# A change to a kernel

A Trainium2 kernel in raw Bass. Each change is traced through the code before it is run; then its result is given, and at the end why.

## The inputs

The reference program's inputs, by name, type and shape:

~~~text
x: float32 [2, 512, 128]
cond_1024: float32 [2, 128]
L0_cond_wi: float32 [128, 128]
L0_cond_ni: float32 [128]
L0_cond_wf: float32 [128, 128]
L0_cond_nf: float32 [128]
L0_cond_wg: float32 [128, 128]
L0_cond_ng: float32 [128]
L0_cond_wo: float32 [128, 128]
L0_cond_no_: float32 [128]
L0_cond_gn: float32 [128]
L0_cond_wm1: float32 [1024, 128]
L0_cond_nm1: float32 [128]
L0_cond_wm2: float32 [128, 512]
L0_cond_nm2: float32 [512]
L0_cond_wa0: float32 [128, 128]
L0_cond_na0: float32 [128]
L0_cond_wa1: float32 [1152, 128]
L0_cond_na1: float32 [128]
L0_cond_wa2: float32 [128, 576]
L0_cond_na2: float32 [576]
L0_cond_wa3: float32 [768, 128]
L0_cond_ba3: float32 [768]
L0_cond_na3: float32 [128]
L0_cond_wr: float32 [768]
L0_cond_wa4: float32 [768, 768]
L0_cond_ba4: float32 [768]
L0_cond_na4: float32 [768]
L1_cond_Wqkv: float32 [128, 384]
L1_cond_Wproj: float32 [128, 128]
L1_cond_bproj: float32 [128]
L1_cond_W1: float32 [128, 512]
L1_cond_b1: float32 [512]
L1_cond_W2: float32 [512, 128]
L1_cond_b2: float32 [128]
L1_cond_g1: float32 [128]
L1_cond_be1: float32 [128]
L1_cond_g2: float32 [128]
L1_cond_be2: float32 [128]
L1_cond_Wada: float32 [128, 768]
L1_cond_bada: float32 [768]
~~~

## The kernel

This version passes the check below. Parts that the changes do not touch are left out, as marked.

~~~python
from contextlib import ExitStack
import numpy as np
import concourse.bass as bass
import concourse.mybir as mybir
FP32 = mybir.dt.float32
BF16 = mybir.dt.bfloat16
ALU = mybir.AluOpType
ACT = mybir.ActivationFunctionType
AX = mybir.AxisListType
P = 128
B = 2
L = 512
D = 128
NT = L // P
H = 16
HD = D // H
MLP = 4 * D
ADA = 576
ADAC = -(-ADA // P)
OUT6 = 6 * D
OC = OUT6 // P
MAGIC = 12582912.0
CLIP = 1e-5
BF16_ONES = 1.0 + 2.0 ** -9 - 2.0 ** -16
BIG = -1e30
def _spans(*items):
    at, out = 0, {}
    for name, width in items:
        out[name] = (at, at + width)
        at += width
    return out, at
CW, CW_N = _spans(("wa0", D), ("wa1", 2 * ADA), ("wa2", ADAC * D), ("wa3", OUT6))
MW, MW_N = _spans(("wi", D), ("wf", D), ("wg", D), ("wo", D), ("wm1", 2 * MLP), ("wm2", MLP))
LW, LW_N = _spans(("Wada", OUT6), ("Wqkv", 3 * D), ("Wproj", D), ("W1", MLP), ("W2", MLP), ("Wqk0", 2 * D))
CR, CR_N = _spans(("c", D), ("na0", D), ("na1", D), ("na2", ADAC * P), ("na3", D), ("sel", 2 * P))
BR, BR_N = _spans(("ni", D), ("nf", D), ("ng", D), ("gn", D), ("no", D), ("nm1", D), ("nm2", MLP),
                  ("ba4", OUT6), ("bproj", D), ("b2", D))
CC, CC_N = _spans(("cT", B), ("g", 2), ("be", 2), ("b1", 4), ("bada", 4),
                  ("ba3", OC), ("wr", OC), ("na4", OC))
R1, R1_N = _spans(("bgate", 2 * D))
KC, KC_N = _spans(("ident", P), ("pickLo", P), ("pickHi", P), ("maskQlo", P), ("maskQhi", P // 2),
                  ("maskKlo", P // 2), ("maskKhi", P), ("count", 16), ("kone", 1))
W4_ROUND = (0, 1, 2, 5)
W4_STEPS = (3, 4)
MAIN = ["wi", "wf", "wg", "wo", "wm1", "wm2"]
WCOL = {n: i for i, n in enumerate(["wa0", "wa1", "wa2", "wa3", "wi", "wf", "wg", "wo", "wm1", "wm2", "wa4"])}
WCOUNT = {"wa0": D * D, "wa1": 2 * ADA * D, "wa2": D * ADA, "wa3": OUT6 * D, "wi": D * D, "wf": D * D,
          "wg": D * D, "wo": D * D, "wm1": 2 * MLP * D, "wm2": D * MLP, "wa4": OUT6 * OUT6}
Q_PART = [0, 0, 0, 1, 2, 1]
K_PART = [1, 2, 0, 0, 0, 1]
SROWS = HD * len(Q_PART)
XROWS = SROWS + 3
ROWS = P // 2
HG = 4
NG = H // HG
HH = H // 2
PICKED = 2
HP = 2 * PICKED
QK_SCALE = (HD ** -0.5, 1.0)
S_ITEMS = [(0, 0, 2), (0, 2, 2), (1, 0, 2), (1, 2, 2)] + [(qt, j, 1) for qt in (2, 3) for j in (0, 2, 1, 3)]
N_GROUPS = B * NG
MAXIMA_AT = 3
def _rotation():
    order = []
    for n in range(N_GROUPS + 1):
        for i in range(len(S_ITEMS)):
            if n < N_GROUPS:
                order.append((n, i))
            if i == MAXIMA_AT and n >= 1:
                order.append((n - 1, "maxima"))
    return order
USES = _rotation()
NUMBER = {what: k for k, what in enumerate(USES)}
SCORES = [sum(i != "maxima" for _, i in USES[:k + 1]) for k in range(len(USES))]
S_BANKS = (4, 5, 7)
ATT_BANKS = (7, 2)
PROJ_BANKS = (4, 3)
XHAT_BANKS = (5, 6)
W1_BANKS = ((7, 4, 5, 0), (2, 3, 0, 2))
W2_BANKS = (1, 4)
E_OLD = {1: 3, 5: 4}
E_NEW = {7: 0, 9: 1, 11: 2}
PV_AT = {6: (0, 1, 3), 10: (2,)}
PV_SLOTS = {0: 2, 1: 4, 3: 4, 2: 5}
SEMAPHORES = [
    "atT_pe", "atT_ready", "at_pe", "attn_ready", "biased", "c_gate", "c_mean", "c_sq", "c_sum", "c_mx", "c_mxb", "s3_pe", "c_mm", "c_q", "c_root", "c_row",
    "c_scale", "c_ssq", "c_tr", "c_xq", "consts_set", "dve_seq", "fT_pe", "fT_ready", "g_ready",
    "gate_pe", "gated", "gelu_ready", "h_ready", "half_ready", "hrow_pe", "inv_ready", "ld_bcast", "ld_col",
    "ld_const", "ld_l1", "ld_mainw", "ld_rows", "ld_x", "ln_bias", "ln_root", "xhat_mid", "ln_var", "low_ready", "m_dq", "m_mean", "m_mm",
    "m_q", "m_q_act", "m_root", "m_ssq", "m_tr", "m_xq", "main_magic", "main_ready", "main_rounded", "masks_ready",
    "minv_ready", "mod_copied", "mod_pe", "mod_ready", "mx_ready", "niT_pe", "ni_ready", "nm_copied", "nm_hi", "nm_left", "nm_mid", "nm_ready", "o_ready",
    "p_ready", "par_ready", "part0", "part1", "part2", "pr_pe", "prod_ready", "pv_pe", "pv_ready", "qk_pe",
    "rest_ready", "picks_init", "picks_ready", "picked_pe", "picked_act", "picked_dve", "s_pe", "s_used", "sg_ready", "sig_ready", "silu_c", "st_pe", "stack_init", "stored", "ug_ready",
    "uhT_pe", "uh_raw", "uh_ready", "uh_ready_act", "v_ones", "v_pe", "v_ready", "w1_pe", "w2_pe", "w4_magic", "w4_ready",
    "w4_rounded", "wm1_pe", "wm2_pe", "wsum_ready", "wtot_pe", "x2_ready", "xh_ready", "xh_ready_dve", "xhatT_pe",
    "xhat_ready", "xmT_ready", "y_ready",
]
def build(nc, x, cond_w, wa4, cond_rows, main_w, l1_w, bcast_rows, cols, rows1, consts, out):
    with ExitStack() as ctx:
        def allocator(stack):
            return lambda name, shape, dt=FP32: stack.enter_context(nc.sbuf_tensor(name, shape, dt))
        ps = ctx.enter_context(nc.psum_tensor("ps", [P, 8 * 512], FP32))
        def bank(i, n=1):
            return ps[:, i * 512:(i + n) * 512]
        sb = allocator(ctx)
        k_f = sb("k_f", [P, KC_N])
        k_b = sb("k_b", [P, KC_N], BF16)
        ones = sb("ones", [P, P])
        unused = sb("unused", [P, 3])
        mhalf = sb("mhalf", [P, 8])
        lw = sb("lw", [P, LW_N])
# ... lines 112 to 129 left out
        QS = [sb(f"QS{b}", [P, HH, L], BF16) for b in range(B)]
        KS = [sb(f"KS{b}", [P, HH, L], BF16) for b in range(B)]
# ... lines 132 to 153 left out
        wsum = mt("wsum", [P, 16])
        wmean = mt("wmean", [P, 16])
        whalf = mt("whalf", [P, 2, 16])
        wraw = mt("wraw", [P, 16])
        winv = mt("winv", [P, 16])
        modraw = mt("modraw", [P, 4 * B])
        gates = mt("gates", [P, 2, B, D])
# ... lines 161 to 164 left out
        cwq = ct("cwq", [P, CW_N], BF16)
        w4 = ct("w4", [P, OC, OUT6])
        w4q = ct("w4q", [P, OC, OUT6], BF16)
        cu = ct("cu", [B, OUT6])
        cq = ct("cq", [B, OUT6])
        cy = ct("cy", [B, OUT6])
        cg = ct("cg", [B, OUT6])
        yc = ct("yc", [P, OC, B])
        gc = ct("gc", [P, OC, B])
        uc = ct("uc", [P, OC, B])
        sqc = ct("sqc", [P, 2, OC, B])
        colv = ct("colv", [P, 12, B])
        cxq = ct("cxq", [P, OC, B], BF16)
        cs = ct("cs", [B, 6, 8])
        dq4 = ct("dq4", [P, B])
# ... lines 180 to 196 left out
        PT = [sb("PT0", [P, 5, 1024])]
# ... lines 198 to 202 left out
        S = {n: ctx.enter_context(nc.semaphore(n)) for n in SEMAPHORES}
        ld_cw = [ctx.enter_context(nc.semaphore(f"ld_cw{i}")) for i in range(4)]
        q_stacked, k_stacked, nm_stacked = ([ctx.enter_context(nc.semaphore(f"{n}_stacked{i}")) for i in range(2)]
                                            for n in ("q", "k", "nm"))
        ld_w4 = [ctx.enter_context(nc.semaphore(f"ld_w4{i}")) for i in range(2)]
        ident = k_f[:, slice(*KC["ident"])]
        ident_b = k_b[:, slice(*KC["ident"])]
        def k_of(name, rows):
            return k_b[rows, slice(*KC[name])]
        def half_rows(j, n=ROWS):
            first = j // 2 * ROWS
            return slice(first, first + n)
        def slot_head(g, j):
            return g * 2 + j % 2
        def tok(t, n=D):
            return slice(t * n, (t + 1) * n)
        def tiles(b):
            return slice(b * NT, (b + 1) * NT)
        def over_tiles(v):
            return v.unsqueeze(1).to_broadcast([P, NT, v.shape[-1]])
        def brow_of(name):
            return brow[:, slice(*BR[name])]
        def crow_of(name, n=None):
            a, z = CR[name]
            return crow[:, a:z if n is None else a + n]
        def par_of(b, i):
            return over_tiles(par[:, b, i * D:(i + 1) * D])
        def cs_of(k, i, j=1):
            return cs[:, k, i:i + j]
        def mean_of(name, p=P):
            return wmean[0:p, WCOL[name]:WCOL[name] + 1]
        def weights(name, c=None):
            a, z = (CW if name in CW else MW)[name]
            n = {"wa2": D, "wm2": D}.get(name, z - a)
            return (cwq if name in CW else mwq)[:, a + (c or 0) * n:a + (c or 0) * n + n]
        COND = [(D, 1, "na0", "wa0", D, 0), (D, 1, "na1", "wa1", 2 * ADA, 1), (ADA, ADAC, "na2", "wa2", D, 0),
                (D, 1, "na3", "wa3", OUT6, 1), (OUT6, OC, "na4", "wa4", OUT6, 0)]
        V3, M_RMS, R_RMS, S_NA, M_NA, R_NA, MX_P, MX, GUARD, STEP, INV, S_RMS = range(12)
        def colv_of(i):
            return colv[:, i, :]
        def over_chunks(v):
            return v.unsqueeze(1).to_broadcast([P, OC, B])
        def ccol_of(name):
            return ccol[:, slice(*CC[name])]
        block = ctx.enter_context(nc.Block())
        def stack_parts(queue, b, i, wanted=range(3)):
            stack, parts, done = ((QS[b], Q_PART, q_stacked[b]), (KS[b], K_PART, k_stacked[b]))[i]
            skip = HP if b == 0 else 0
            for want in wanted:
                queue.wait_ge((S["part0"], S["part1"], S["part2"])[want], 2 * b + i + 1)
                for slot in [s for s, p in enumerate(parts) if p == want]:
                    for half in range(2):
                        first = half * ROWS + slot * HD
                        queue.dma_start(stack[first:first + HD, skip:, :],
                                        part[b][i][want][half * ROWS + skip * HD:(half + 1) * ROWS, :]
                                        ).then_inc(done, 16)
        @block.sync
        def _(sp):
            sp.dma_start(crow[:, :], cond_rows).then_inc(S["ld_rows"], 16)
            for i, name in enumerate(("wa0", "wa1", "wa2", "wa3")):
                sp.dma_start(cw[:, slice(*CW[name])], cond_w[:, slice(*CW[name])]).then_inc(ld_cw[i], 16)
                if i == 0:
                    sp.dma_start(k_f[:, :], consts).then_inc(S["ld_const"], 16)
                    sp.dma_start(ccol[:, :], cols).then_inc(S["ld_col"], 16)
            sp.dma_start(xs[:, :, :], x.rearrange("p (t d) -> p t d", d=D)).then_inc(S["ld_x"], 16)
# ... lines 268 to 293 left out
        def _(pool):
# ... lines 295 to 300 left out
            def root(r, v):
                return nc.gpsimd.tensor_tensor(r, v, mhalf[0:v.shape[0], 0:v.shape[-1]], ALU.pow)
            def low(dst, src, name):
                c = WCOL[name]
                nc.gpsimd.tensor_scalar(dst, src, whalf[:, 1, c:c + 1], None, ALU.is_lt).then_inc(S["low_ready"], 1)
            def c_root(n, k):
                pool.wait_ge(S["c_mean"], n + 1)
                root(cs_of(k, 2), cs_of(k, 1)).then_inc(S["c_root"], 1)
            c_root(0, 0)
            nc.gpsimd.memset(picks[:, :, :, :, :].bitcast(FP32), 0.0).then_inc(S["picks_init"], 1)
            c_root(1, 1)
            pool.wait_ge(S["half_ready"], 2)
            for name in ("wa2", "wa3"):
                a, z = CW[name]
                low(cwq[:, a:z], cw[:, a:z], name)
            c_root(2, 2)
            c_root(3, 3)
            pool.wait_ge(S["half_ready"], 3)
            for c in W4_STEPS:
                low(w4q[:, c, :], w4[:, c, :], "wa4")
# ... lines 321 to 383 left out
            def split_maxima(n):
                nm = negmax[n % 2][:, :, :].rearrange("p t (a h) -> p t a h", a=2)
                left = nmrest[:, :, :].rearrange("p t (a h) -> p t a h", a=2)
                pt = nmpart[n % 2]
                pool.wait_ge(S["s_used"], len(S_ITEMS) * (n + 1))
                nc.gpsimd.tensor_copy(pt[:, :, :, 0, :], nm).then_inc(S["nm_hi"], 1)
                pool.wait_ge(S["nm_hi"], n + 1)
# ... lines 391 to 405 left out
        def _(act):
            def magnitudes(src, name, c=0):
                nc.scalar.activation(junk[:, 0:src.shape[-1]], src, ACT.Abs,
                                     accum_out=wsum[:, WCOL[name] + c:WCOL[name] + c + 1]
                                     ).then_inc(S["wsum_ready"], 1)
            def load_table(fn, i):
                nc.scalar.activation(unused[:, i:i + 1], ones[:, 0:1], fn)
# ... lines 413 to 452 left out
            def round4(c):
                nc.scalar.activation(w4[:, c, :], w4[:, c, :], ACT.Copy, bias=MAGIC, scale=winv[:, 10:11]
                                     ).then_inc(S["w4_magic"], 1)
                act.wait_ge(S["w4_magic"], W4_ROUND.index(c) + 1)
                nc.scalar.activation(w4q[:, c, :], w4[:, c, :], ACT.Copy, bias=-MAGIC).then_inc(S["w4_rounded"], 1)
            act.wait_ge(S["inv_ready"], 1)
            round4(W4_ROUND[0])
            round4(W4_ROUND[1])
# ... lines 461 to 471 left out
            for i, name in enumerate(MAIN):
                a, z = MW[name]
                act.wait_ge(S["inv_ready"], 2 if i < 4 else 3)
                nc.scalar.activation(mw[:, a:z], mw[:, a:z], ACT.Copy, bias=MAGIC, scale=winv[:, WCOL[name]:WCOL[name] + 1]
                                     ).then_inc(S["main_magic"], 1)
# ... lines 477 to 485 left out
            def squares(src, b, stage, width=D, ts=range(NT)):
                ring = 4 if width == D else 2
                for t in ts:
                    old = ssqs[0] - (ring - 1 if width == D or ssqs[0] > 4 * B * NT else 0)
                    if old > 0:
                        act.wait_ge(S["m_ssq"], old)
                    at = ssqs[0] % ring * width
                    nc.scalar.activation(junk[:, at:at + width], src(t), ACT.Square,
                                         accum_out=ssq[b][:, stage, t:t + 1]).then_inc(S["m_ssq"], 1)
                    ssqs[0] += 1
            def to_columns(dst, src, n):
                act.wait_ge(S["m_tr"], n + 1)
                nc.scalar.activation(dst, src, ACT.Copy, bias=-MAGIC).then_inc(S["m_xq"], 1)
# ... lines 499 to 501 left out
            def gate(b, j):
                act.wait_ge(S["m_mm"], 3 * b + j + 1)
                act.wait_ge(S["m_dq"], b + 1)
                for t in range(NT):
                    ins = nc.scalar.activation(fg[b][:, j, t, :], bank(4 * b + (3, 0, 1)[j])[:, tok(t)], ACT.Sigmoid,
                                               scale=dq[b][:, j, t:t + 1])
                ins.then_inc(S["sig_ready"], 1)
# ... lines 509 to 539 left out
            def quantise(b, stage, dst):
                act.wait_ge(S["minv_ready"], B * (stage - 1) + b + 1)
                for t in range(NT // 2, NT):
                    nc.scalar.activation(dst[:, t, :], dst[:, t, :], ACT.Copy, bias=MAGIC,
                                         scale=minv[b][:, 0, t:t + 1]
                                         ).then_inc(S["uh_ready_act" if stage == 4 else "m_q_act"], 1)
            for b in range(B):
                quantise(b, 2, u3[b][:, 0, :, :])
            def centre(b, n, done):
                act.wait_ge(S["ln_bias"], n)
                for t in range(b * NT, b * NT + NT):
                    ins = nc.scalar.activation(xhat[:, t, :], xs[:, t, :], ACT.Identity, bias=nbias[:, t:t + 1],
                                               scale=rstd[:, t:t + 1])
                ins.then_inc(done, 1)
# ... lines 554 to 583 left out
            def modulate_columns(b, i):
                act.wait_ge(S["xhatT_pe"], B * i + b + 1)
                src = bank((1, XHAT_BANKS[b])[i])
                nc.scalar.activation(xmT[b][:, :], src, ACT.Identity, bias=scol[:, i, b:b + 1],
                                     scale=gcol[:, i, b:b + 1]).then_inc(S["xmT_ready"], 1)
            def columns_of_attention(b):
                act.wait_ge(S["atT_pe"], b + 1)
                nc.scalar.activation(xmT[b][:, :], bank(ATT_BANKS[b]), ACT.Copy).then_inc(S["atT_ready"], 1)
# ... lines 592 to 595 left out
            def picked(g, low, i, n, bk):
                act.wait_ge(S["picked_pe"], n)
                if i == 0:
                    ins = nc.scalar.activation(QS[0][:, slot_head(g, low), :], bank(bk), ACT.Copy)
                else:
                    ins = nc.scalar.activation(KS[0][:, slot_head(g, low), :], bank(bk), ACT.Identity,
                                               bias=k_f[:, KC["kone"][0]:KC["kone"][1]])
                ins.then_inc(S["picked_act"], 1)
# ... lines 604 to 624 left out
            def exp_slot(n, s):
                if s == 0 and n >= 2:
                    act.wait_ge(S["pv_pe"], n - 1)
                use = 5 * n + s
                act.wait_ge(S["st_pe"], use + 1)
                nc.scalar.activation(PT[n % 2][:, s, :], bank(2 * (use % 2), 2), ACT.Exp
                                     ).then_inc(S["p_ready"], 1)
            def copy_values(n):
                act.wait_ge(S["pv_pe"], n + 1)
                if n >= 2:
                    act.wait_ge(S["at_pe"], n - 1)
                nc.scalar.activation(pvs[n % 2][:, :], bank(6), ACT.Copy).then_inc(S["pv_ready"], 1)
            def copy_maxima(n):
                k = NUMBER[n, "maxima"]
                act.wait_ge(S["s_pe"], k + 1)
                if n >= 2:
                    act.wait_ge(nm_stacked[n % 2], 32 * (n // 2))
                nc.scalar.activation(nmT[n % 2][:, :], bank(S_BANKS[k % 3])[0:3 * HG, 0:L // 2].bitcast(BF16), ACT.Copy
                                     ).then_inc(S["nm_copied"], 1)
# ... lines 644 to 662 left out
            def gelu(b):
                for c in range(MLP // P):
                    act.wait_ge(S["w1_pe"], 4 * b + c + 1)
                    nc.scalar.activation(hid[b][:, c * L:(c + 1) * L], bank(W1_BANKS[b][c]), ACT.Gelu,
                                         bias=ccol[:, CC["b1"][0] + c:CC["b1"][0] + c + 1]
                                         ).then_inc(S["gelu_ready"], 1)
# ... lines 669 to 672 left out
        def _(dve):
            seq = [0]
            def then(ins):
                seq[0] += 1
                ins.then_inc(S["dve_seq"], 1)
                dve.wait_ge(S["dve_seq"], seq[0])
            def later(ins):
                seq[0] += 1
                ins.then_inc(S["dve_seq"], 1)
            def settle():
                dve.wait_ge(S["dve_seq"], seq[0])
            V = nc.vector
            def means(first, n, total, i):
                cols = slice(first, first + n)
                a = KC["count"][0]
                dve.wait_ge(S["wtot_pe"], total)
                if first == 10:
                    then(V.tensor_reduce(wraw[:, cols], bank(7)[:, 10:10 + OC], AX.X, ALU.add))
                src = wraw if first == 10 else bank(7)
                then(V.tensor_tensor(wraw[:, cols], src[:, cols], k_f[:, a + first:a + first + n], ALU.mult))
                V.tensor_scalar(wmean[:, cols], wraw[:, cols], CLIP, None, ALU.max)
                V.tensor_scalar(whalf[:, 0, cols], wraw[:, cols], CLIP, 0.5, ALU.max, ALU.mult)
                V.tensor_scalar(whalf[:, 1, cols], wraw[:, cols], CLIP, -0.5, ALU.max, ALU.mult
                                ).then_inc(S["half_ready"], 1)
                dve.wait_ge(S["half_ready"], i)
            def high(dst, src, name, lows):
                c = WCOL[name]
                if lows:
                    dve.wait_ge(S["low_ready"], lows)
                then(V.scalar_tensor_tensor(dst, src, whalf[:, 0, c:c + 1], dst, ALU.is_gt, ALU.subtract))
            def ternary(dst, src, name):
                c = WCOL[name]
                then(V.tensor_scalar(dst, src, whalf[:, 1, c:c + 1], None, ALU.is_lt))
                high(dst, src, name, 0)
            def clip4(c):
                dve.wait_ge(S["w4_rounded"], W4_ROUND.index(c) + 1)
                then(V.tensor_scalar(w4q[:, c, :], w4q[:, c, :], -1.0, 1.0, ALU.max, ALU.min))
            def high4(c):
                high(w4q[:, c, :], w4[:, c, :], "wa4", 2 + W4_STEPS.index(c) + 1)
            def ln_stats(ts, eps):
                for t in ts:
                    V.bn_stats(bnst[:, t, :], xs[:, t, :]).then_inc(S["dve_seq"], 1)
                    seq[0] += 1
                dve.wait_ge(S["dve_seq"], seq[0])
                for t in ts:
                    V.bn_aggr(bnmv[:, t, :], bnst[:, t, :]).then_inc(S["dve_seq"], 1)
                    seq[0] += 1
                dve.wait_ge(S["dve_seq"], seq[0])
                V.tensor_scalar(veps[:, ts[0]:ts[-1] + 1], bnmv[:, ts[0]:ts[-1] + 1, 1], eps, None, ALU.add
                                ).then_inc(S["ln_var"], 1)
            def ln_apply(ts, n, done=None):
                dve.wait_ge(S["ln_root"], n)
                for t in ts:
                    ins = V.tensor_scalar(xhat[:, t, :], xs[:, t, :], bnmv[:, t, 0:1], rstd[:, t:t + 1],
                                          ALU.subtract, ALU.mult)
                    if done is not None and t == ts[-1]:
                        ins.then_inc(done, 1)
                    elif t == ts[-1]:
                        then(ins)
            def ln_bias(b, n):
                dve.wait_ge(S["ln_root"], n)
                V.scalar_tensor_tensor(nbias[:, tiles(b)], bnmv[:, tiles(b), 0], -1.0, rstd[:, tiles(b)],
                                       ALU.mult, ALU.mult).then_inc(S["ln_bias"], 1)
            def c_mean(k, n, i, eps):
                dve.wait_ge(S["c_ssq"], i)
                V.tensor_scalar(cs_of(k, 1), cs_of(k, 0), 1.0 / n, eps, ALU.mult, ALU.add).then_inc(S["c_mean"], 1)
            def c_quantise(k, i):
                n, chunks, _, w, _, _ = COND[k]
                then(V.tensor_reduce(cs_of(k, 3), cu[:, 0:n], AX.X, ALU.max, apply_absolute_value=True))
                dve.wait_ge(S["c_root"], i)
                then(V.scalar_tensor_tensor(cs_of(k, 4), cs_of(k, 1), CLIP / 127, cs_of(k, 2), ALU.mult, ALU.mult))
                then(V.scalar_tensor_tensor(cs_of(k, 5), cs_of(k, 3), 1.0 / 127, cs_of(k, 4), ALU.mult, ALU.max))
                then(V.reciprocal(cs_of(k, 6), cs_of(k, 5)))
                V.tensor_scalar(cq[:, 0:chunks * P], cu[:, 0:chunks * P], cs_of(k, 6), MAGIC, ALU.mult, ALU.add
                                ).then_inc(S["c_q"], 1)
            def row_done(ins, i):
                ins.then_inc(S["c_row"], 1)
                dve.wait_ge(S["c_row"], i)
            def c_scale(k):
                n, chunks, _, w, _, _ = COND[k]
                V.scalar_tensor_tensor(cs_of(k, 7), cs_of(k, 5), mean_of(w, B), cs_of(k, 2), ALU.mult, ALU.mult
                                       ).then_inc(S["c_scale"], 1)
            def c_columns(k):
                chunks = COND[k][1]
                dve.wait_ge(S["c_tr"], k + 1)
                V.tensor_scalar(cxq[:, 0:chunks, :].rearrange("p c b -> p (c b)"), bank(6)[:, 0:chunks * B],
                                MAGIC, None, ALU.subtract).then_inc(S["c_xq"], 1)
            dve.wait_ge(S["silu_c"], 1)
            dve.wait_ge(S["consts_set"], 3)
# ... lines 762 to 764 left out
            dve.wait_ge(S["ld_const"], 16)
            V.tensor_copy(k_b[:, :], k_f[:, :]).then_inc(S["masks_ready"], 1)
            means(0, 2, 1, 1)
            ternary(weights("wa0"), cw[:, slice(*CW["wa0"])], "wa0")
            c_scale(0)
# ... lines 770 to 772 left out
            dve.wait_ge(S["c_scale"], 1)
            row_done(V.tensor_scalar(cy[:, 0:D], bank(0)[0:B, 0:D], cs_of(0, 7), None, ALU.mult), 1)
            then(V.tensor_tensor(cu[:, 0:D], cy[:, 0:D], crow_of("na1"), ALU.mult))
            c_mean(1, D, 2, 1e-8)
            c_quantise(1, 2)
            c_scale(1)
            c_columns(1)
            means(2, 2, 2, 2)
            dve.wait_ge(S["ld_x"], 16)
            ln_stats(list(range(NT)), 1e-6)
# ... lines 783 to 790 left out
            c_quantise(2, 3)
            c_scale(2)
            c_columns(2)
            high(weights("wa3"), cw[:, slice(*CW["wa3"])], "wa3", 2)
            means(10, 1, 3, 3)
            V.reciprocal(winv[:, 10:11], wmean[:, 10:11]).then_inc(S["inv_ready"], 1)
            dve.wait_ge(S["c_mm"], 3)
            dve.wait_ge(S["c_scale"], 3)
            row_done(V.tensor_scalar(cy[:, 0:D], bank(0)[0:B, 0:D], cs_of(2, 7), None, ALU.mult), 3)
            then(V.tensor_tensor(cu[:, 0:D], cy[:, 0:D], crow_of("na3"), ALU.mult))
            c_mean(3, D, 4, 1e-8)
            c_quantise(3, 4)
            c_scale(3)
            c_columns(3)
            def column_mean(i, total, mean, eps):
                dve.wait_ge(S["c_sum"], i + 1)
                then(V.tensor_reduce(colv_of(total), bank(6)[:, 32 + 16 * i:32 + 16 * i + OC * B]
                                     .rearrange("p (c b) -> p b c", b=B), AX.X, ALU.add))
                V.tensor_scalar(colv_of(mean), colv_of(total), 1.0 / OUT6, eps, ALU.mult, ALU.add
                                ).then_inc(S["c_mean"], 1)
            dve.wait_ge(S["s3_pe"], 1)
            then(V.tensor_copy(colv_of(V3), bank(0)[:, 256:256 + B]))
            dve.wait_ge(S["c_mm"], 4)
            for b in range(B):
                ins = V.scalar_tensor_tensor(yc[:, :, b], bank(1)[:, 0:OC * B].rearrange("p (c b) -> p c b", b=B)[:, :, b],
                                             colv[:, V3, b:b + 1], ccol_of("ba3"), ALU.mult, ALU.add)
            then(ins)
            V.tensor_tensor(sqc[:, 0, :, :], yc[:, :, :], yc[:, :, :], ALU.mult).then_inc(S["c_sq"], 1)
            clip4(0)
            clip4(1)
            column_mean(0, S_RMS, M_RMS, 1e-6)
            high4(3)
            dve.wait_ge(S["c_root"], 5)
            then(V.tensor_tensor(gc[:, :, :], yc[:, :, :], over_chunks(colv_of(R_RMS)), ALU.mult))
            then(V.tensor_tensor(gc[:, :, :], gc[:, :, :], ccol_of("wr").unsqueeze(2).to_broadcast([P, OC, B]), ALU.mult))
            V.tensor_tensor(sqc[:, 1, :, :], gc[:, :, :], gc[:, :, :], ALU.mult).then_inc(S["c_sq"], 1)
            then(V.tensor_tensor(uc[:, :, :], gc[:, :, :], ccol_of("na4").unsqueeze(2).to_broadcast([P, OC, B]), ALU.mult))
            V.tensor_reduce(colv_of(MX_P), uc[:, :, :].rearrange("p c b -> p b c"), AX.X, ALU.max,
                            apply_absolute_value=True).then_inc(S["c_mx"], 1)
            column_mean(1, S_NA, M_NA, 1e-8)
            dve.wait_ge(S["c_mxb"], 1)
            later(V.tensor_reduce(colv_of(MX), bank(5)[:, 0:B * P].rearrange("p (b n) -> p b n", b=B), AX.X, ALU.max))
            means(4, 4, 4, 4)
            V.reciprocal(winv[:, 4:8], wmean[:, 4:8]).then_inc(S["inv_ready"], 1)
            dve.wait_ge(S["c_root"], 6)
            settle()
            then(V.scalar_tensor_tensor(colv_of(GUARD), colv_of(M_NA), CLIP / 127, colv_of(R_NA), ALU.mult, ALU.mult))
            then(V.scalar_tensor_tensor(colv_of(STEP), colv_of(MX), 1.0 / 127, colv_of(GUARD), ALU.mult, ALU.max))
            then(V.reciprocal(colv_of(INV), colv_of(STEP)))
            then(V.tensor_tensor(uc[:, :, :], uc[:, :, :], over_chunks(colv_of(INV)), ALU.mult))
            then(V.tensor_scalar(uc[:, :, :], uc[:, :, :], MAGIC, None, ALU.add))
            V.tensor_scalar(cxq[:, :, :], uc[:, :, :], MAGIC, None, ALU.subtract).then_inc(S["c_xq"], 1)
            high4(4)
            clip4(2)
            clip4(5)
            V.tensor_scalar(unused[:, 2:3], k_f[:, 0:1], 0.0, None, ALU.mult).then_inc(S["w4_ready"], 1)
            then(V.scalar_tensor_tensor(dq4[:, :], colv_of(STEP), mean_of("wa4"), colv_of(R_NA), ALU.mult, ALU.mult))
            means(8, 2, 5, 5)
            V.reciprocal(winv[:, 8:10], wmean[:, 8:10]).then_inc(S["inv_ready"], 1)
            ln_stats(list(range(NT, B * NT)), 1e-6)
            ln_apply(list(range(NT)), 1)
            dve.wait_ge(S["ld_bcast"], 16)
            def parameters(b):
                dve.wait_ge(S["c_mm"], 5 + b)
                V.scalar_tensor_tensor(par[:, b, :], bank(2 * b, 2)[:, 0:OUT6], dq4[:, b:b + 1], brow_of("ba4"),
                                       ALU.mult, ALU.add).then_inc(S["par_ready"], 1)
                dve.wait_ge(S["par_ready"], b + 1)
            def modulate(b, i):
                then(V.scalar_tensor_tensor(mx[b][:, :, :], par_of(b, i + 1), 1.0, xhat[:, tiles(b), :],
                                            ALU.add, ALU.mult))
                V.tensor_tensor(mx[b][:, :, :], mx[b][:, :, :], par_of(b, i), ALU.add).then_inc(S["mx_ready"], 1)
            def m_mean(b, stage, width=D, eps=1e-8):
                dve.wait_ge(S["m_ssq"], (B * stage + b + 1) * NT if width == D else B * NT * (stage + 1) - (B - 1 - b))
                V.tensor_scalar(vms[b][:, stage, :], ssq[b][:, stage, :], 1.0 / width, eps, ALU.mult, ALU.add
                                ).then_inc(S["m_mean"], 1)
            def m_steps(b, stage):
                n = 3 if stage == 0 else 1
                dve.wait_ge(S["m_root"], B * stage + b + 1)
                then(V.scalar_tensor_tensor(guard[b][:, :], vms[b][:, stage, :], CLIP / 127, rms[b][:, stage, :],
                                            ALU.mult, ALU.mult))
                then(V.scalar_tensor_tensor(stepq[b][:, 0:n, :], amax[b][:, 0:n, :], 1.0 / 127,
                                            guard[b][:, :].unsqueeze(1).to_broadcast([P, n, NT]),
                                            ALU.mult, ALU.max))
                ins = V.reciprocal(minv[b][:, 0:n, :], stepq[b][:, 0:n, :])
                n = B * (0, 0, 1, 2, 3)[stage] + b + 1
                ins.then_inc(S["minv_ready"], 1)
                dve.wait_ge(S["minv_ready"], n)
            def m_scales(b, stage, names):
                for j, name in enumerate(names):
                    ins = V.scalar_tensor_tensor(dq[b][:, j, :], stepq[b][:, j, :], mean_of(name), rms[b][:, stage, :],
                                                 ALU.mult, ALU.mult)
                ins.then_inc(S["m_dq"], 1)
                return ins
            def m_quantise(b, j, ts=range(NT)):
                for t in ts:
                    ins = V.tensor_scalar(u3[b][:, j, t, :], u3[b][:, j, t, :], minv[b][:, j, t:t + 1], MAGIC,
                                          ALU.mult, ALU.add)
                ins.then_inc(S["m_q"], 1)
# ... lines 889 to 893 left out
            def main_clip(first, end):
                cols = slice(MW[MAIN[first]][0], MW[MAIN[end - 1]][1])
                dve.wait_ge(S["main_rounded"], end)
                V.tensor_scalar(mwq[:, cols], mwq[:, cols], -1.0, 1.0, ALU.max, ALU.min).then_inc(S["main_ready"], 1)
            main_clip(0, 4)
            for b in range(B):
# ... lines 900 to 904 left out
                dve.wait_ge(S["ug_ready"], b + 1)
                then(V.tensor_reduce(amax[b][:, :, :], u3[b][:, :, :, :], AX.X, ALU.max, apply_absolute_value=True))
                m_steps(b, 0)
                m_quantise(b, 0)
# ... lines 909 to 920 left out
            def silu(b, j):
                for t in range(NT):
                    ins = V.scalar_tensor_tensor(fg[b][:, j, t, :], bank(4 * b + (3, 0, 1)[j])[:, tok(t)],
                                                 dq[b][:, j, t:t + 1], fg[b][:, j, t, :], ALU.mult, ALU.mult)
                then(ins)
# ... lines 926 to 951 left out
            for b in range(B):
                m_mean(b, 2)
                if b == 0:
                    dve.wait_ge(S["ug_ready"], B + 1)
                later(V.tensor_reduce(amax[b][:, 0, :], u3[b][:, 0, :, :], AX.X, ALU.max, apply_absolute_value=True))
            settle()
            for b in range(B):
                m_steps(b, 2)
                m_quantise(b, 0, range(NT // 2))
                m_scales(b, 2, ["wo"])
            def residual(b, src, i, done=None):
                then_n = [V.scalar_tensor_tensor(mx[b][:, t, :], src[:, tok(t)], dq[b][:, 0, t:t + 1],
                                                 par[:, b, i * D:(i + 1) * D], ALU.mult, ALU.mult)
                          for t in range(NT)]
                then(then_n[-1])
                ins = V.tensor_tensor(xs[:, tiles(b), :], xs[:, tiles(b), :], mx[b][:, :, :], ALU.add)
                if done is not None:
                    seq_wait(ins, done, b + 1)
                else:
                    then(ins)
            def seq_wait(ins, done, value):
                ins.then_inc(done, 1)
                dve.wait_ge(done, value)
# ... lines 975 to 988 left out
            for b in range(B):
                m_mean(b, 3)
                if b == 0:
                    dve.wait_ge(S["ug_ready"], B + 2)
                later(V.tensor_reduce(amax[b][:, 0, :], u3[b][:, 0, :, :], AX.X, ALU.max, apply_absolute_value=True))
            settle()
            for b in range(B):
# ... lines 996 to 1022 left out
            def gated_copies(b):
                dve.wait_ge(S["uhT_pe"], b + 1)
                for c in range(MLP // P // 2, MLP // P):
                    V.tensor_scalar(xh[b][:, c, :], bank(4 * b + c), -MAGIC, None, ALU.add
                                    ).then_inc(S["xh_ready_dve"], 1)
            gated_copies(0)
# ... lines 1029 to 1037 left out
            def split_rest(b):
                for i in range(2):
                    dve.wait_ge(S["part0"], 2 * b + i + 1)
                    V.scalar_tensor_tensor(rest[b][i][:, :], bank(2 + i), QK_SCALE[i], part[b][i][0][:, :],
                                           ALU.mult, ALU.subtract).then_inc(S["rest_ready"], 1)
            def split_last(b):
                for i in range(2):
                    dve.wait_ge(S["part1"], 2 * b + i + 1)
                    V.tensor_tensor(part[b][i][2][:, :], rest[b][i][:, :], part[b][i][1][:, :], ALU.subtract
                                    ).then_inc(S["part2"], 1)
# ... lines 1048 to 1050 left out
            for low in range(2):
                dve.wait_ge(S["picked_pe"], 2 * low + 2)
                V.tensor_scalar(KS[0][:, slot_head(0, low), :], bank(5 + 2 * low),
                                k_f[:, KC["kone"][0]:KC["kone"][1]], None, ALU.add).then_inc(S["picked_dve"], 1)
            def row_maxima(n, i):
                qt, h0, nh = S_ITEMS[i]
                k = NUMBER[n, i]
                w = (qt + 1) * P
                if n >= 2 and i == 0:
                    dve.wait_ge(S["nm_ready"], n - 1)
                dve.wait_ge(S["s_pe"], k + 1)
                V.tensor_reduce(negmax[n % 2][:, qt, h0:h0 + nh],
                                bank(S_BANKS[k % 3])[:, 0:nh * w].rearrange("p (h w) -> p h w", w=w),
                                AX.X, ALU.max, negate=True).then_inc(S["s_used"], 1)
            def divide(n):
                b, g = divmod(n, NG)
                dve.wait_ge(S["at_pe"], n + 1)
                src = bank(6).rearrange("p (n w) -> p n w", w=32)
                then(V.reciprocal(rden[n % 2][:, :, :], src[:, :, HD:HD + 1]))
                V.tensor_tensor(attn[b][:, :, g * HG * HD:(g + 1) * HG * HD].rearrange("p t (h d) -> p t h d", d=HD),
                                src[:, :, 0:HD].rearrange("p (t h) d -> p t h d", h=HG),
                                rden[n % 2][:, :, :].rearrange("p (t h) d -> p t h d", h=HG)
                                .to_broadcast([P, NT, HG, HD]), ALU.mult).then_inc(S["attn_ready"], 1)
            def add_attention(b):
                dve.wait_ge(S["pr_pe"], b + 1)
                dve.wait_ge(S["biased"], b + 1)
                then(V.tensor_tensor(xs[:, tiles(b), :], xs[:, tiles(b), :],
                                     bank(PROJ_BANKS[b]).rearrange("p (t d) -> p t d", d=D), ALU.add))
                ln_stats(list(range(b * NT, b * NT + NT)), 1e-5)
            for n in range(N_GROUPS + 3):
                for i in range(len(S_ITEMS)):
                    if n < N_GROUPS:
                        row_maxima(n, i)
# ... lines 1084 to 1103 left out
        def _(pe):
            T = nc.tensor
            def totals(first, n, sums):
                pe.wait_ge(S["wsum_ready"], sums)
                T.matmul(bank(7)[:, first:first + n], ones[:, :], wsum[:, first:first + n], start=True, stop=True
                         ).then_inc(S["wtot_pe"], 1)
            def c_transpose(k):
                pe.wait_ge(S["c_q"], k + 1)
                for c in range(COND[k][1]):
                    ins = T.transpose(bank(6)[:, c * B:(c + 1) * B], cq[:, tok(c)], ident[0:B, 0:B])
                ins.then_inc(S["c_tr"], 1)
            def c_product(k):
                n, chunks, _, w, n_out, bk = COND[k]
                pe.wait_ge(S["c_xq"], k + 1)
                for a in range(0, n_out, 512):
                    z = min(a + 512, n_out)
                    for c in range(chunks):
                        ins = T.matmul(bank(bk + a // 512)[0:B, 0:z - a], cxq[:, c, :], weights(w, c)[:, a:z],
                                       start=(c == 0), stop=(c == chunks - 1))
                ins.then_inc(S["c_mm"], 1)
# ... lines 1124 to 1127 left out
            c_product(0)
            totals(2, 2, 4)
            c_transpose(1)
            c_product(1)
            c_transpose(2)
            c_product(2)
            totals(10, OC, 10)
            pe.wait_ge(S["ld_l1"], 32)
            pe.wait_ge(S["silu_c"], 2)
            a = LW["Wada"][0]
            for i, j in enumerate((0, 1, 3, 4)):
                ins = T.matmul(bank(4)[:, 16 + B * i:16 + B * (i + 1)], lw[:, a + j * D:a + (j + 1) * D], scT[:, :],
                               start=True, stop=True)
            ins.then_inc(S["mod_pe"], 1)
            c_transpose(3)
            pe.wait_ge(S["c_scale"], 4)
            a = CR["sel"][0]
            for b in range(B):
                ins = T.matmul(bank(0)[:, 256 + b:256 + b + 1], crow[:, a + b * P:a + (b + 1) * P], cs_of(3, 7),
                               start=True, stop=True)
            ins.then_inc(S["s3_pe"], 1)
            pe.wait_ge(S["c_xq"], 4)
            for c in range(OC):
                ins = T.matmul(bank(1)[:, c * B:(c + 1) * B], weights("wa3")[:, tok(c)], cxq[:, 0, :],
                               start=True, stop=True)
            ins.then_inc(S["c_mm"], 1)
            def column_sum(i):
                pe.wait_ge(S["c_sq"], i + 1)
                T.matmul(bank(6)[:, 32 + 16 * i:32 + 16 * i + OC * B], ones[:, :],
                         sqc[:, i, :, :].rearrange("p c b -> p (c b)"), start=True, stop=True).then_inc(S["c_sum"], 1)
            column_sum(0)
            totals(4, 4, 14)
            column_sum(1)
            pe.wait_ge(S["c_mx"], 1)
            for b in range(B):
                ins = T.matmul(bank(5)[:, tok(b)], colv[:, MX_P, b:b + 1].to_broadcast([P, P]),
                               ident, start=True, stop=True)
            ins.then_inc(S["c_mxb"], 1)
            pe.wait_ge(S["c_xq"], 5)
            pe.wait_ge(S["w4_ready"], 1)
            for b in range(B):
                if b:
                    totals(8, 2, 16)
                for a in range(0, OUT6, 512):
                    z = min(a + 512, OUT6)
                    for c in range(OC):
                        ins = T.matmul(bank(2 * b + a // 512)[:, 0:z - a], cxq[:, c, b:b + 1].to_broadcast([P, P]),
                                       w4q[:, c, a:z], start=(c == 0), stop=(c == OC - 1))
                ins.then_inc(S["c_mm"], 1)
            a = LW["Wada"][0]
            g0 = R1["bgate"][0]
            for i, j in enumerate((2, 5)):
                for b in range(B):
                    dst = bank(5)[:, (2 * i + b) * D:(2 * i + b + 1) * D]
                    T.matmul(dst, scT[:, b:b + 1].to_broadcast([P, P]), lw[:, a + j * D:a + (j + 1) * D],
                             start=True, stop=False)
                    ins = T.matmul(dst, ones[0:1, :], row1[:, g0 + i * D:g0 + (i + 1) * D], start=False, stop=True)
            ins.then_inc(S["gate_pe"], 1)
            def to_columns(dst, src, done):
                for t in range(NT):
                    ins = T.transpose(dst[:, tok(t)], src(t), ident)
                ins.then_inc(done, 1)
            def rows_product(b, dst, j, name, done):
                for t in range(NT):
                    ins = T.matmul(dst[:, tok(t)], xq3[b][:, j, tok(t)], weights(name), start=True, stop=True)
                ins.then_inc(done, 1)
            pe.wait_ge(S["mod_copied"], 2)
            pe.wait_ge(S["main_ready"], 1)
            for b in range(B):
                for j in range(3):
                    if j < 2:
                        pe.wait_ge(S["m_q"], 2 * b + j + 1)
                    else:
                        pe.wait_ge(S["m_q_act"], NT * (b + 1))
                    to_columns(bank(4 * b + j), lambda t: u3[b][:, j, t, :], S["m_tr"])
                for j, name in enumerate(("wi", "wf", "wg")):
                    pe.wait_ge(S["m_xq"], 3 * b + j + 1)
                    rows_product(b, bank(4 * b + (3, 0, 1)[j]), j, name, S["m_mm"])
                pe.wait_ge(S["sig_ready"], 3 * b + 1)
                to_columns(bank(4 * b + 2), lambda t: fg[b][:, 1, t, :], S["fT_pe"])
            for b in range(B):
                pe.wait_ge(S["ni_ready"], b + 1)
                to_columns(bank(4 * b + 3), lambda t: orow[b][:, t, :], S["niT_pe"])
            for b in range(B):
                pe.wait_ge(S["h_ready"], b + 1)
                to_columns(bank(4 * b), lambda t: hT[b][:, tok(t)], S["hrow_pe"])
            for b in range(B):
# ... lines 1215 to 1235 left out
            def gated_columns(b, ts):
                half = NT // 2
                for t in ts:
                    if t < half:
                        pe.wait_ge(S["uh_ready"], half * b + t + 1)
                    else:
                        pe.wait_ge(S["uh_ready_act"], half * b + t - half + 1)
                    for c in range(MLP // P):
                        ins = T.transpose(bank(4 * b + c)[:, tok(t)], uh[b][:, t, tok(c)], ident)
                if ts[-1] == NT - 1:
                    ins.then_inc(S["uhT_pe"], 1)
            def second_product(b):
                pe.wait_ge(S["xh_ready"], 2 * (b + 1))
                pe.wait_ge(S["xh_ready_dve"], 2 * (b + 1))
                for t in range(NT):
                    for c in range(MLP // P):
                        ins = T.matmul(bank(4 * b)[:, tok(t)], xh[b][:, c, tok(t)], weights("wm2", c),
                                       start=(c == 0), stop=(c == MLP // P - 1))
                ins.then_inc(S["wm2_pe"], 1)
# ... lines 1255 to 1259 left out
            def pick(g, low, i, p, bk):
                pe.wait_ge((S["part0"], S["part1"], S["part2"])[p], i + 1)
                return T.matmul(bank(bk), picks[:, i, p, slot_head(g, low), :], part[0][i][p][:, :],
                                start=(p == 0), stop=(p == 2))
# ... lines 1264 to 1293 left out
            def bank_free(k):
                if k >= 3 and USES[k - 3][1] == "maxima":
                    pe.wait_ge(S["nm_copied"], USES[k - 3][0] + 1)
                elif k >= 3:
                    pe.wait_ge(S["s_used"], SCORES[k - 3])
            def score_item(n, i):
# ... lines 1300 to 1307 left out
                elif i == 0:
                    pe.wait_ge(q_stacked[b], 32 * len(Q_PART))
                    pe.wait_ge(k_stacked[b], 32 * len(K_PART))
                for j in range(nh):
                    h = slot_head(g, h0 + j)
# ... lines 1313 to 1318 left out
            def maxima(n):
                k = NUMBER[n, "maxima"]
                bank_free(k)
                pe.wait_ge(S["nm_ready"], n + 1)
                dst = bank(S_BANKS[k % 3])[0:3 * HG, 0:L // 2].bitcast(BF16)
                for t in range(NT):
                    ins = T.transpose(dst[:, tok(t)], nmpart[n % 2][:, t, :, :, :].rearrange("p a c h -> p (a c h)"), ident_b)
                ins.then_inc(S["s_pe"], 1)
            def p_at(j, kt):
                half, low = divmod(j, 2)
                if kt == 2:
                    return 4, half * L + low * 2 * P
                return low if kt == 0 else 2 + low, half * L + (3 * P if kt == 3 else 0)
# ... lines 1332 to 1369 left out
            def values_rows(n):
                pe.wait_ge(S["pv_ready"], n + 1)
                to_columns(bank(6), lambda t: pvs[n % 2][:, tok(t)], S["at_pe"])
            def columns_of_attention(b):
                pe.wait_ge(S["attn_ready"], NG * (b + 1))
                to_columns(bank(ATT_BANKS[b]), lambda t: attn[b][:, t, :], S["atT_pe"])
            def projection(b):
                pe.wait_ge(S["gated"], 4 * B)
                pe.wait_ge(S["atT_ready"], b + 1)
                for t in range(NT):
                    ins = T.matmul(bank(PROJ_BANKS[b])[:, tok(t)], xmT[b][:, tok(t)], wproj_g[:, b, :],
                                   start=True, stop=True)
                ins.then_inc(S["pr_pe"], 1)
            def norm_columns(b):
                pe.wait_ge(S["xhat_ready"], B + b + 1)
                to_columns(bank(XHAT_BANKS[b]), lambda t: xhat[:, b * NT + t, :], S["xhatT_pe"])
            def up(b, cs):
                pe.wait_ge(S["xmT_ready"], B + b + 1)
                a = LW["W1"][0]
                for c in cs:
                    T.matmul(bank(W1_BANKS[b][c]), lw[:, a + c * P:a + (c + 1) * P], xmT[b][:, :],
                             start=True, stop=True).then_inc(S["w1_pe"], 1)
            def down(b, t, c, dst):
                pe.wait_ge(S["gelu_ready"], 4 * b + c + 1)
                return T.matmul(dst, hid[b][:, c * L + t * P:c * L + (t + 1) * P], w2_g[:, b, c * D:(c + 1) * D],
                                start=(c == 0), stop=(c == MLP // P - 1))
# ... lines 1396 to 1440 left out
def kernel(**inputs):
# ... lines 1442 to 1447 left out
    def chunks(w):
        return w.reshape(-1, P, w.shape[1]).transpose(1, 0, 2).reshape(P, -1)
    def pad(v, n):
        return _np.concatenate([v, _np.zeros((n - v.shape[0],) + v.shape[1:], v.dtype)])
    def rows2(v):
        return _np.broadcast_to(v, (B, v.shape[-1]))
# ... lines 1454 to 1488 left out
    for name, v in packed.items():
        v = _np.ascontiguousarray(v)
        arrays[f"in_{name}"] = v
        args.append(nc.dram_tensor(f"in_{name}", v.shape, _mybir.dt.from_np(v.dtype), kind="ExternalInput").ap())
    args.append(nc.dram_tensor("out_rows", (P, B * NT * D), FP32, kind="ExternalOutput").ap())
# ... lines 1494 to 1498 left out
~~~

## The check

Each version is built for the chip and then run in the instruction-level simulator with its race detector on. The run must end, and the outputs must be finite and agree with the reference within bounds. A version can fail by a data race, a semaphore race, a deadlock, NaN or inf, wrong values, a read of memory that it has not written, or a refusal by the build. The simulator fills memory that was never written with NaN and refuses most reads of bytes that still belong to an earlier tile. The race detector takes semaphore waits and drains, with what follows from them, as order. Queue order serves between TensorE's matmuls and transposes, except in the row-tile case below; on another engine it does not order a compute instruction's write after an earlier compute instruction's read, whatever the distance. It also counts as data races, when nothing orders them, two engines on one PSUM bank and 32-partition quadrant, reads included; two matmuls from different row tiles of one tiling mode into one bank and quadrant; and two Pool instructions in which different Q7 cores both read or both write the same 16 partitions, the cores being counted from each operand's start partition. A wait on an engine's compute instruction covers its earlier compute instructions. Most reads of SBUF or PSUM bytes last written under another tensor's name are refused, padding included.

## Change 1, to the kernel above

~~~diff
--- before.py
+++ after.py
@@ -42,6 +42,7 @@
                   ("maskKlo", P // 2), ("maskKhi", P), ("count", 16), ("kone", 1))
 W4_ROUND = (0, 1, 2, 5)
 W4_STEPS = (3, 4)
+W4_ORDER = (0, 1, 3, 4, 2, 5)
 MAIN = ["wi", "wf", "wg", "wo", "wm1", "wm2"]
 WCOL = {n: i for i, n in enumerate(["wa0", "wa1", "wa2", "wa3", "wi", "wf", "wg", "wo", "wm1", "wm2", "wa4"])}
 WCOUNT = {"wa0": D * D, "wa1": 2 * ADA * D, "wa2": D * ADA, "wa3": OUT6 * D, "wi": D * D, "wf": D * D,
@@ -827,11 +828,11 @@
             then(V.tensor_tensor(uc[:, :, :], gc[:, :, :], ccol_of("na4").unsqueeze(2).to_broadcast([P, OC, B]), ALU.mult))
             V.tensor_reduce(colv_of(MX_P), uc[:, :, :].rearrange("p c b -> p b c"), AX.X, ALU.max,
                             apply_absolute_value=True).then_inc(S["c_mx"], 1)
+            clip4(2)
             column_mean(1, S_NA, M_NA, 1e-8)
             dve.wait_ge(S["c_mxb"], 1)
             later(V.tensor_reduce(colv_of(MX), bank(5)[:, 0:B * P].rearrange("p (b n) -> p b n", b=B), AX.X, ALU.max))
-            means(4, 4, 4, 4)
-            V.reciprocal(winv[:, 4:8], wmean[:, 4:8]).then_inc(S["inv_ready"], 1)
+            high4(4)
             dve.wait_ge(S["c_root"], 6)
             settle()
             then(V.scalar_tensor_tensor(colv_of(GUARD), colv_of(M_NA), CLIP / 127, colv_of(R_NA), ALU.mult, ALU.mult))
@@ -840,10 +841,11 @@
             then(V.tensor_tensor(uc[:, :, :], uc[:, :, :], over_chunks(colv_of(INV)), ALU.mult))
             then(V.tensor_scalar(uc[:, :, :], uc[:, :, :], MAGIC, None, ALU.add))
             V.tensor_scalar(cxq[:, :, :], uc[:, :, :], MAGIC, None, ALU.subtract).then_inc(S["c_xq"], 1)
-            high4(4)
-            clip4(2)
-            clip4(5)
-            V.tensor_scalar(unused[:, 2:3], k_f[:, 0:1], 0.0, None, ALU.mult).then_inc(S["w4_ready"], 1)
+            dve.wait_ge(S["w4_rounded"], len(W4_ROUND))
+            V.tensor_scalar(w4q[:, W4_ROUND[3], :], w4q[:, W4_ROUND[3], :], -1.0, 1.0, ALU.max, ALU.min
+                            ).then_inc(S["w4_ready"], 1)
+            means(4, 4, 4, 4)
+            V.reciprocal(winv[:, 4:8], wmean[:, 4:8]).then_inc(S["inv_ready"], 1)
             then(V.scalar_tensor_tensor(dq4[:, :], colv_of(STEP), mean_of("wa4"), colv_of(R_NA), ALU.mult, ALU.mult))
             means(8, 2, 5, 5)
             V.reciprocal(winv[:, 8:10], wmean[:, 8:10]).then_inc(S["inv_ready"], 1)
@@ -1164,15 +1166,16 @@
                                ident, start=True, stop=True)
             ins.then_inc(S["c_mxb"], 1)
             pe.wait_ge(S["c_xq"], 5)
-            pe.wait_ge(S["w4_ready"], 1)
             for b in range(B):
                 if b:
                     totals(8, 2, 16)
                 for a in range(0, OUT6, 512):
                     z = min(a + 512, OUT6)
-                    for c in range(OC):
+                    for c in W4_ORDER:
+                        if c == W4_ROUND[3]:
+                            pe.wait_ge(S["w4_ready"], 1)
                         ins = T.matmul(bank(2 * b + a // 512)[:, 0:z - a], cxq[:, c, b:b + 1].to_broadcast([P, P]),
-                                       w4q[:, c, a:z], start=(c == 0), stop=(c == OC - 1))
+                                       w4q[:, c, a:z], start=(c == W4_ORDER[0]), stop=(c == W4_ORDER[-1]))
                 ins.then_inc(S["c_mm"], 1)
             a = LW["Wada"][0]
             g0 = R1["bgate"][0]
~~~

### Trace

1. The diff, in order.
 - Constants: `W4_ORDER = (0, 1, 3, 4, 2, 5)` is added. It names the six chunks of `w4q`.
 - DVE, first spot: `clip4(2)` moves up, before `column_mean(1, S_NA, M_NA, 1e-8)`. It touches `w4q[:, 2, :]`, `w4_rounded`, `dve_seq`.
 - DVE, second spot: `means(4, 4, 4, 4)` and the `winv[:, 4:8]` reciprocal leave the place after the MX reduce, and `high4(4)` takes it. This touches `wtot_pe`, bank 7, `half_ready`, `inv_ready`, `w4q[:, 4, :]`, `low_ready`.
 - DVE, third spot: after the fifth `c_xq` increment come a wait for `w4_rounded` 4, a clip of chunk 5 that increments `w4_ready`, then `means(4, 4, 4, 4)` and its reciprocal. The dummy write to `unused[:, 2:3]` goes.
 - PE: `pe.wait_ge(S["w4_ready"], 1)` moves from before the `b` loop to before chunk 5. The `c` loop follows `W4_ORDER`, with start on chunk 0 and stop on chunk 5. It touches banks 0 to 3.

2. Accumulation order. For each `b` and each `a` (0 to 512, then 512 to 768), chunks run 0, 1, 3, 4, 2, 5. `start=(c == W4_ORDER[0])` is true only at chunk 0 and `stop=` only at chunk 5. The set equals `range(OC)` with OC = 768/128 = 6. One group is open per bank: bank 0 then 1 for b=0, bank 2 then 3 for b=1. `totals(8, 2, 16)` lies between the two `b` trips, in bank 7. The sums are whole.

3. Are chunks 0, 1, 3, 4, 2 ready when PE reads them before `w4_ready`? PE first does `pe.wait_ge(S["c_xq"], 5)`. `c_columns(0)` to `c_columns(3)` give 1 to 4, and the `cxq` write gives 5. On DVE before it stand `clip4(0)`, `clip4(1)`, `high4(3)`, `clip4(2)`, `high4(4)`, each ended by `then`, which waits for its own completion. The wait for 5 therefore covers all five chunks.

4. Chunk 5: DVE waits `w4_rounded` ≥ 4, clips `w4q[:, 5, :]` in place and increments `w4_ready` on that instruction. PE waits for 1 before its first chunk-5 matmul. Later repeats of the wait return at once. The operands are bf16 in SBUF, as in `clip4`, so the instruction is legal.

5. Can the earlier waits form a cycle? `clip4(2)` waits for the third `w4_rounded` from ACT. ACT prints `round4(W4_ROUND[0])` and `[1]`, then lines 461 to 471 are left out, so the place of `round4` for chunks 2 and 5 is not visible. The printed ACT wait for `inv_ready` 2 belongs to the main-weight loop after those lines. No printed line makes those rounds wait on the moved DVE work. `high4(4)` waits `low_ready` 2+1+1 = 4, and Pool issues that in `for c in W4_STEPS` before the left-out tail, right after its wait on `half_ready` 3, which comes from `means(10, 1, 3, 3)`. No cycle shows.

6. MX handling: `later(...)` reduces bank 5, then `high4(4)` ends in `then`, which waits for the whole `dve_seq` count, and `settle()` follows. GUARD and STEP read finished values. Bank 6 is read in `column_mean(1, ...)` after `c_sum` 2, unchanged. Banks 5 and 6 are done with before the fifth `c_xq`.

7. The removed `means(4, 4, 4, 4)`: what order did its old place supply? Its printed body waits `wtot_pe` 4 and then reads PSUM: `src = wraw if first == 10 else bank(7)` and `V.tensor_tensor(wraw[:, cols], src[:, cols], ...)`, so DVE reads `bank(7)[:, 4:8]`, all 128 partitions. In the old place the read completed (`then`) before the fifth `c_xq`. PE, after `c_xq` 5, reaches `totals(8, 2, 16)` in the trip b=1, which writes `bank(7)[:, 8:10]`, all 128 partitions. The old order was read, `c_xq` 5, write.

8. In the new place the read follows both `c_xq` 5 and the increment of `w4_ready`. PE's waits on the way to `totals(8, 2, 16)` are `c_xq` 5, `w4_ready` 1 (b=0, chunk 5), and `wsum_ready` 16. By hand: DVE finishes the chunk 5 clip, `w4_ready` is 1, PE runs chunk 5 for a=0, then the six chunks for a=512, then `totals`. DVE meanwhile waits `wtot_pe` 4, which was met long ago, and issues the bank 7 read. Neither of the first two waits covers that read, because both increments sit on earlier DVE instructions.

9. Does `wsum_ready` 16 close it? Its increments come from ACT's `magnitudes`: 4 conditioning weights, 6 chunks of wa4 (total 10), 4 main weights (14), then wm1 and wm2 (16). To order the DVE read, the last two would have to follow ACT's wait for `inv_ready` 2, which comes after the moved means. The calls for wm1 and wm2 are not printed. The main loop for wi to wo does contain that wait, and a placement inside it cannot be ruled out from the shown lines; a placement before it, with the other magnitude sums, gives no order. The printed synchronization contains no edge.

10. Are different columns a defence? The Trainium skill's PSUM page states that two engines on one bank and 32-partition quadrant collide even at disjoint columns, and that a TensorE write against a VectorE read is such a pair. Columns 4 to 8 and 8 to 10 share bank 7 in all four quadrants. Earlier pairs were guarded: `totals(10, ...)` follows `c_xq` 3, after `means(2, ...)`; `totals(4, ...)` follows `c_xq` 4, after `means(10, ...)`. The moved call breaks that pattern for `totals(8, ...)`.

11. Remaining places. `means(8, 2, 5, 5)` waits `wtot_pe` 5 and comes after `means(4, ...)` on DVE, so `half_ready` reaches 4 then 5 in order. `inv_ready` still steps 1, 2, 3. `dq4` reads STEP and `mean_of("wa4")`, both settled earlier. Dropping the `unused` write removes no reader. The next PE write to bank 7 after these is far later.

12. Weighing: the chunk order, clips and semaphore counts hold. The first fault is the DVE read of `bank(7)[:, 4:8]`, which no printed wait orders before PE's `totals(8, 2, 16)` write to bank 7. Timing would usually let the short DVE read go first, but the check asks for order, not distance. Only an unseen placement of the wm1 and wm2 sums behind `inv_ready` 2 could save it. The forecast is a data race on PSUM bank 7.

Verdict before the run: it fails with a data race (chance of passing: 19 in 100).

### Result

The version failed with a data race.

~~~text
PsumBankConflict: PSUM bank conflict (core 0): PE WRITE(ps) and the earlier DVE READ(ps) both use PSUM bank 7, partitions 0-31, and nothing orders them: the earlier instruction is DVE instruction #96 and engine PE is only synchronized with DVE instructions through #95.
Prior Instruction I-1075 : DVE TensorTensor wait:S[wtot_pe]>=4 out=[dt.float32@wraw_set+4:[[16, 128], [1, 4]]] in=[dt.float32@ps_set+3588:[[4096, 128], [1, 4]], dt.float32@k_f_set+772:[[785, 128], [1, 4]]] op=AluOpType.mult  update:S[dve_seq]++1
Current Instruction I-1859 :  PE Matmult wait:S[wsum_ready]>=16 out=[dt.float32@ps_set+3592:[[4096, 128], [1, 2]]] in=[dt.float32@wsum_set+8:[[16, 128], [1, 2]], dt.float32@ones_set:[[128, 128], [1, 128]]] start_tensor_calc=True stop_tensor_calc=True tile_size=(128, 128) tile_position=(0, 0)  update:S[wtot_pe]++1
~~~

## Trying a fix

Steps 7 to 10 found it: `ps_set+3588` is bank 7, column 4, read by DVE #96; PE's write at 3592 is column 8, ordered only through #95. PE needs `half_ready` 4 before `totals(8, 2, 16)`; this leaves the moved `means(4, 4, 4, 4)` where the change put it.

~~~diff
--- before.py
+++ after.py
@@ -1169,4 +1169,5 @@
             for b in range(B):
                 if b:
+                    pe.wait_ge(S["half_ready"], 4)
                     totals(8, 2, 16)
                 for a in range(0, OUT6, 512):
~~~

`means` waits for its bank 7 read before the instruction that raises `half_ready` to 4, so PE's write follows that read. The fifth increment needs `wtot_pe` 5, which PE gives after the new wait, so the count is safe. DVE needs only `wtot_pe` 4 there, already issued by PE, so no cycle arises. The remaining risk is a later fault in left-out lines; it weighs little. Chance of passing: 92 in 100.

The patched version passed the check.

The run confirms that the added wait for `half_ready` 4 gives the order; the patched version was not run on a chip. The patch cures the fault: the moved `means(4, 4, 4, 4)` stays behind the `w4_ready` increment. It gives up one overlap: at b=1 the PE queue, the b=1 products included, can no longer go ahead of that read. The printed lines show no second place to mend.

## Why change 1 failed

The deciding rule is on the Trainium skill's PSUM page: two engines on one bank and quadrant need order, even at disjoint columns. Before the change, the read ended in `then` ahead of the fifth `c_xq` increment, and PE's wait for that count protected `totals(8, 2, 16)`.

A run on a chip could go wrong too: by that page overlapping accesses raise `PSUM_COLLISION` and the reader mostly gets wrong data. Whether they overlap is untested.

The trace in hindsight. Steps 7, 8 and 10 decided it, and they hold.

Step 9 left open whether `wsum_ready` 16 could supply an order through the unprinted sums for wm1 and wm2. The result settles that it does not, since the reported matmul carries that wait and is still unordered. Step 5 rested on left-out ACT lines for the absence of a cycle; the patched version keeps the same rounds, and its run ends.

To carry over. When a PSUM read or write is moved later past a semaphore increment on its engine, list the other engines' waits on that increment and check whether one of them was the only thing ordering another engine's later read or write in the same bank and 32-partition quadrant, disjoint columns included.
